# Rescheduled start-up loads (projection weights, bias row, first X tiles) and a reworked final layer-norm tail split between VectorE and GpSimd

A Trainium2 kernel in raw Bass, reviewed for correctness before it was run.

## The reference

~~~python
import numpy as np
import jax
import jax.numpy as jnp
def _softmax(x, axis=-1):
    return jax.nn.softmax(x, axis=axis)
def _gelu(x):
    return jax.nn.gelu(x, approximate=True)
def _silu(x):
    return jax.nn.silu(x)
def _sigmoid(x):
    return jax.nn.sigmoid(x)
def _layernorm(x, axis=-1, eps=1e-05):
    m = jnp.mean(x, axis=axis, keepdims=True)
    v = jnp.var(x, axis=axis, keepdims=True)
    return (x - m) / jnp.sqrt(v + eps)
def _scatter_add(tgt, idx, src, axis=0):
    return tgt.at[idx].add(src)
def _segment_sum(src, seg, n):
    return jax.ops.segment_sum(src, seg, n)
kernel_name = 'mk_seq_postln_d1_jaxref_r4_444ed0'
def setup_inputs(seed: int=0):
    np.random.seed(seed)
    _w = jnp.asarray
    def _L0_attn_setup():
        import jax, jax.numpy as jnp
        import numpy as np
        STAGES = 3
        CAUSAL = True
        def sine_positional_encoding(T, D, dtype=jnp.float32):
            pos = jnp.arange(T, dtype=dtype)[:, None]
            i = jnp.arange(D)[None, :]
            angle = pos / jnp.power(jnp.asarray(10000.0, dtype), (2 * (i // 2)).astype(dtype) / D)
            return jnp.where(i % 2 == 0, jnp.sin(angle), jnp.cos(angle))
        key = jax.random.key(seed)
        kX, kWp, kbp, kWf, kbf = jax.random.split(key, 5)
        B, T, D = (4, 1024, 256)
        X = jax.random.normal(kX, (B, T, D), dtype=jnp.float32)
        Wp = jax.random.normal(kWp, (D, (STAGES + 1) * D), dtype=jnp.float32) / np.sqrt(D)
        bp = jnp.zeros(((STAGES + 1) * D,), dtype=jnp.float32)
        Wf = jax.random.normal(kWf, (D, STAGES * D), dtype=jnp.float32) / np.sqrt(D)
        bf = jnp.zeros((STAGES * D,), dtype=jnp.float32)
        return {'X': X, 'Wp': Wp, 'bp': bp, 'Wf': Wf, 'bf': bf}
    _L0_attn_in = _L0_attn_setup()
    def _L0_ffn_setup():
        import jax, jax.numpy as jnp
        import numpy as np
        DIM = 256
        HIDDEN = 768
        SCALE = 1.0 / 127.0
        def _dequant(w_int, dtype):
            return w_int.astype(dtype) * jnp.asarray(SCALE, dtype)
        key = jax.random.key(seed)
        k_x, k_g, k_u, k_d = jax.random.split(key, 4)
        x = jax.random.normal(k_x, (4, 512, DIM), dtype=jnp.float32)
        w_gate = jax.random.randint(k_g, (HIDDEN, DIM), -127, 128, dtype=jnp.int32)
        w_up = jax.random.randint(k_u, (HIDDEN, DIM), -127, 128, dtype=jnp.int32)
        w_down = jax.random.randint(k_d, (DIM, HIDDEN), -127, 128, dtype=jnp.int32)
        return {'x': x, 'w_gate': w_gate, 'w_up': w_up, 'w_down': w_down}
    _L0_ffn_in = _L0_ffn_setup()
    _d = {'L0_attn_X': _L0_attn_in['X'], 'L0_attn_Wp': _L0_attn_in['Wp'], 'L0_attn_bp': _L0_attn_in['bp'], 'L0_attn_Wf': _L0_attn_in['Wf'], 'L0_attn_bf': _L0_attn_in['bf'], 'L0_ffn_w_gate': _L0_ffn_in['w_gate'], 'L0_ffn_w_up': _L0_ffn_in['w_up'], 'L0_ffn_w_down': _L0_ffn_in['w_down']}
    _x0 = _d['L0_attn_X']
    _d['L0_attn_X'] = jax.random.normal(jax.random.fold_in(jax.random.key(seed), 1), (4, 2048, 256), dtype=_x0.dtype)
    del _x0
    return _d
def reference(L0_attn_X, L0_attn_Wp, L0_attn_bp, L0_attn_Wf, L0_attn_bf, L0_ffn_w_gate, L0_ffn_w_up, L0_ffn_w_down):
    def _L0_attn_ref(X, Wp, bp, Wf, bf):
        import jax, jax.numpy as jnp
        import numpy as np
        STAGES = 3
        CAUSAL = True
        def sine_positional_encoding(T, D, dtype=jnp.float32):
            pos = jnp.arange(T, dtype=dtype)[:, None]
            i = jnp.arange(D)[None, :]
            angle = pos / jnp.power(jnp.asarray(10000.0, dtype), (2 * (i // 2)).astype(dtype) / D)
            return jnp.where(i % 2 == 0, jnp.sin(angle), jnp.cos(angle))
        B, T, D = X.shape
        xp = (jnp.einsum('btd,de->bte', X, Wp) + bp).reshape(B, T, STAGES + 1, D)
        pos = sine_positional_encoding(T, D, X.dtype)
        f = (pos @ Wf + bf).reshape(T, STAGES, D)
        if CAUSAL:
            xp = jnp.concatenate([xp, jnp.zeros_like(xp)], axis=1)
            f = jnp.concatenate([f, jnp.zeros_like(f)], axis=0)
        L = xp.shape[1]
        F = jnp.fft.rfft(f, axis=0)
        y = xp[:, :, 0, :]
        for i in range(STAGES):
            conv = jnp.fft.irfft(jnp.fft.rfft(y, axis=1) * F[None, :, i, :], n=L, axis=1)
            y = conv * xp[:, :, i + 1, :]
        return y[:, :T, :] if CAUSAL else y
    def _L0_ffn_ref(x, w_gate, w_up, w_down):
        import jax, jax.numpy as jnp
        import numpy as np
        DIM = 256
        HIDDEN = 768
        SCALE = 1.0 / 127.0
        def _dequant(w_int, dtype):
            return w_int.astype(dtype) * jnp.asarray(SCALE, dtype)
        wg = _dequant(w_gate, x.dtype)
        wu = _dequant(w_up, x.dtype)
        wd = _dequant(w_down, x.dtype)
        gate = jnp.einsum('bsd,hd->bsh', x, wg)
        up = jnp.einsum('bsd,hd->bsh', x, wu)
        h = jax.nn.silu(gate) * up
        return jnp.einsum('bsh,dh->bsd', h, wd)
    x = L0_attn_X
    x = _layernorm(x + _L0_attn_ref(x, L0_attn_Wp, L0_attn_bp, L0_attn_Wf, L0_attn_bf), axis=-1)
    x = _layernorm(x + _L0_ffn_ref(x, L0_ffn_w_gate, L0_ffn_w_up, L0_ffn_w_down), axis=-1)
    return x
_drawn_inputs = setup_inputs
def setup_inputs(seed=0):
    import zlib
    import numpy as np
    out = dict(_drawn_inputs(seed))
    spreads = {'L0_attn_bp': (0.0, 0.1), 'L0_attn_bf': (0.0, 0.1)}
    factors = {}
    for name, (base, spread) in spreads.items():
        noise = np.random.default_rng([zlib.crc32(name.encode()), seed]).standard_normal(out[name].shape)
        drawn = base * np.exp(spread * noise) if base else spread * noise
        out[name] = jnp.asarray(drawn.astype(out[name].dtype))
    for name, factor in factors.items():
        out[name] = (out[name] * factor).astype(out[name].dtype)
    return out
~~~

## The kernel before

This version passed the check below.

Parts that the change does not touch are left out, as marked.

~~~python
from contextlib import ExitStack
import numpy as np
import concourse.bass as bass
from concourse import mybir
F32 = mybir.dt.float32
F16 = mybir.dt.float16
I32 = mybir.dt.int32
F32R = mybir.dt.float32r
ALU = mybir.AluOpType
ACT = mybir.ActivationFunctionType
P = 128
NB, T, D = 4, 2048, 256
NS = 3
NA = T // P
NG, CG = 4, 64
W = NB * CG
KEEP = 47
NF = P // 2
NU = NS * NG
NE = NA - 1
NQ, CQ = 8, 8
QW = CQ * NB
NSUB, CS = 4, 16
NPAIR = NA // 2
NGATE = NPAIR + 1
TSLOT = 3
XTS = 3
XSS = 4
PBK = 4
KT = D // P
NL = 2 * P
HID = 768
HM = HID // P
NTOK = NB * P
NSEG = 8
EPS = 1e-5
XS = 2.0 ** 10
HS = 2.0 ** -2
QS = 1.0 / 127.0
def program(nc, XT, X, WP, BP, WF, BFC, BFR, POSR, CM, CB, EF, EI, ONES, IDENT, WGT, WUT, WDT, OUT):
    fscr_ap = nc.dram_tensor("filter_rows", [NS * D, NL * 2], F16).ap()
    gate_ap = nc.dram_tensor("gates", [NS, NA, P, NG * W], F32).ap()
    with ExitStack() as ctx:
        def sb(name, shape, dt=F32, scope=ctx):
            return scope.enter_context(nc.sbuf_tensor(name, shape, dt))
        def sem(name):
            return ctx.enter_context(nc.semaphore(name))
        def turned(i):
            return i % 2
        def taps(m):
            return slice(0, P) if turned(m // 2) else slice(P - 1, NL - 1)
        bank = [ctx.enter_context(nc.psum_tensor(f"bank{i}", [P, 512], F32)) for i in range(8)]
        y = sb("y", [P, NG, NA, W])
# ... lines 54 to 59 left out
        bst = sb("bst", [P, 2, NB, 6])
        mv = sb("mv", [P, 2, NB, 2])
        rs = sb("rs", [P, 2, NB])
        nb = sb("nb", [P, 2, NB])
        minus = sb("minus", [P, NB])
        mhalf = sb("mhalf", [P, NB])
        epst = sb("epst", [P, NB])
        tick = sb("tick", [P, 2])
        warm = sb("warm", [P, 1])
        with ExitStack() as ffn:
# ... lines 70 to 73 left out
            zz = sb("zz", [P, NB, D], F32, ffn)
            oo = sb("oo", [P, 2, NB, D], F32, ffn)
        ef = sb("ef", [P, NA, 2, P], F16)
        ei = sb("ei", [P, 2, T])
# ... lines 78 to 92 left out
        xs = sb("xs", [P, XSS, 2, KT, P], F32R)
        bp = sb("bp", [P, (NS + 1) * D])
        posr = sb("posr", [P, 2, 2, P])
        bfc = sb("bfc", [P, NS * D // P])
# ... lines 97 to 105 left out
        with nc.sbuf_tensor("wps", [P, 2, KT, (NS + 1) * D], F32R) as wps:
# ... lines 107 to 109 left out
        junk = yl1[:, 0:NA // NSEG]
        zl = x1[:, 0]
        wg = wq[:, 0].rearrange("p (k h) -> p k h", k=KT)
        wu = wq[:, 1].rearrange("p (k h) -> p k h", k=KT)
# ... lines 114 to 122 left out
        wp_in = [sem(f"wp_in{k}") for k in range(3)]
        bp_in = sem("bp_in")
        s_tab = sem("s_tab")
        s_ones = sem("s_ones")
# ... lines 127 to 135 left out
        xt_in = [sem(f"xt_in{k}") for k in range(XTS)]
        x0_in = [sem(f"x0_in{b}") for b in range(NB)]
        wp_hi = sem("wp_hi")
        wp_lo = sem("wp_lo")
# ... lines 140 to 148 left out
        norm_done = sem("norm_done")
        norm_sum = sem("norm_sum")
        ebits_ready = sem("ebits_ready")
        scale_ready = sem("scale_ready")
        ys_ready = sem("ys_ready")
        yh_ready = sem("yh_ready")
        yl_ready = sem("yl_ready")
        toep_done = sem("toep_done")
        toep_out = sem("toep_out")
        st_done = sem("st_done")
        mult_done = sem("mult_done")
        r_done = sem("r_done")
        z_done = sem("z_done")
        gated = sem("gated")
        id_in = sem("id_in")
        w_in = [sem(f"w_in{k}") for k in range(4)]
        w_cast = sem("w_cast")
        xr_in = [sem(f"xr_in{k}") for k in range(2)]
        x1_ready = sem("x1_ready")
        stats = sem("stats")
        mean_ready = sem("mean_ready")
        var_ready = sem("var_ready")
        neg_ready = sem("neg_ready")
        root_ready = sem("root_ready")
        rstd = sem("rstd")
        const_ready = sem("const_ready")
        x1n_ready = sem("x1n_ready")
        tr_done = sem("tr_done")
        xh_ready = sem("xh_ready")
        xhn_ready = sem("xhn_ready")
        xln_ready = sem("xln_ready")
        xh_in = [sem(f"xh_in{k}") for k in range(2)]
        xl_in = [sem(f"xl_in{k}") for k in range(2)]
        xl_ready = sem("xl_ready")
        g_done = sem("g_done")
        u_done = sem("u_done")
        sg_ready = sem("sg_ready")
        hf_ready = sem("hf_ready")
        hh_ready = sem("hh_ready")
        hl_ready = sem("hl_ready")
        hl_last = sem("hl_last")
        oo_last = sem("oo_last")
        d_done = sem("d_done")
        zz_ready = sem("zz_ready")
        oo_ready = sem("oo_ready")
        out_done = [sem(f"out_done{k}") for k in range(2)]
        xview = X.rearrange("b (a t) d -> t a b d", t=P)
        oview = OUT.rearrange("b (a t) d -> t a b d", t=P)
        w_src = [w[:, h * n:(h + 1) * n] for w, n in ((WGT, 1), (WUT, 1), (WDT, HM // 2)) for h in range(2)]
        NT = NA * NB
        c_bank = (bank[6], bank[7], bank[1])
        def scale(u):
            return scl[:, u % 3:u % 3 + 1].bitcast(F32)
# ... lines 202 to 211 left out
        def add_x(eng, k):
            eng.tensor_tensor(x1[:, k % 2].rearrange("p b (g c) -> p b g c", g=NG),
                              y[:, :, k, :].rearrange("p g (c b) -> p b g c", b=NB),
                              xr[:, k % 2].rearrange("p b (g c) -> p b g c", g=NG), ALU.add).then_inc(x1_ready, 1)
        def turns(k):
            return 16 * ((k + 1) // 2)
# ... lines 218 to 221 left out
        with nc.Block() as block:
            @block.sync
            def _(sp):
                def load_x(m):
                    sp.dma_start(xt[:, m % XTS], XT[:, :, m % NA]).then_inc(xt_in[m % XTS], 16)
                def load_filter(s):
                    u, j = s // NSUB, s % NSUB
                    i, g = u // NG, u % NG
                    src = bass.AP(tensor=fscr_ap.tensor, offset=(i * D + g * CG + j * CS) * (2 * NL),
                                  ap=[[2, P], [2 * NL, CS], [1, 2 * P]])
                    sp.dma_start(toep[:, slot(s)], src).then_inc(toep_in[slot(s)], 16)
                def load_piece(q):
                    src = bass.AP(tensor=fscr_ap.tensor, offset=q * CQ * (2 * NL), ap=[[2, P], [2 * NL, CQ], [1, 2 * P]])
                    sp.dma_start(toep[:, 0, q % 2 * CQ:(q % 2 + 1) * CQ], src).then_inc(piece_in[q % 2], 16)
                def load_gate(u, q):
                    sp.dma_start(gate[:, 4 * q:4 * q + 4], gate_ap[u // NG, 4 * q:4 * q + 4, :, u % NG * W:(u % NG + 1) * W]
                                 .rearrange("a p w -> p a w")).then_inc(gate_in[q], 16)
                def load_rows(k):
                    sp.dma_start(xr[:, k % 2], xview[:, k]).then_inc(xr_in[k % 2], 16)
                def load_weights(e):
                    sp.dma_start(wi[:, e % 4].rearrange("p (k h) -> p k h", k=w_src[e].shape[1]), w_src[e]).then_inc(
                        w_in[e % 4], 16)
                for b in range(NB):
                    sp.dma_start(xt[:, 0, :, b], XT[:, :, 0, b]).then_inc(x0_in[b], 16)
                sp.wait_ge(wp_in[0], 16)
                sp.wait_ge(wp_in[1], 16)
                load_x(1)
                sp.dma_start(wf[:], WF).then_inc(s_wf, 16)
                sp.dma_start(posr[:], POSR).then_inc(s_wf, 16)
                sp.dma_start(bfc[:], BFC).then_inc(s_wf, 16)
                load_x(2)
                for m in range(2 * NA):
                    p, a = m // NA, m % NA
                    if m + XTS < 2 * NA:
                        sp.wait_ge(x_lo, NB * (m + 1))
                        load_x(m + XTS)
                    if m == 3:
                        sp.wait_ge(f_rows, 6)
                        sp.dma_start(fscr_ap.rearrange("(m p) l -> p m l", p=P),
                                     frow.rearrange("p m l h -> p m (l h)")).then_inc(f_stored, 16)
                    if m == 8:
                        sp.wait_ge(f_stored, 16)
                        sp.wait_ge(wp_lo, 3)
                        load_piece(0)
                        load_piece(1)
                    if p == 1 and a in (3, 5, 6, 8, 9, 11):
                        q = (a - 3) // 3 * 2 + (a - 3) % 3 // 2
                        sp.wait_ge(toep_done, q + 1)
                        load_piece(q + 2)
                    if p == 1 and a in (12, 14):
                        sp.wait_ge(toep_done, NQ - 1 + (a - 12) // 2)
                        load_piece(NQ + (a - 12) // 2)
                    if p == 1 and a == 13:
# ... lines 275 to 315 left out
                def store(k):
                    sp.wait_ge(oo_ready, k * NB + NB + 1)
                    sp.dma_start(oview[:, k], oo[:, k % 2]).then_inc(out_done[k % 2], 16)
                def store_half(k, h):
                    sp.wait_ge(oo_ready, k * NB + h + 3)
                    if h:
                        sp.wait_ge(oo_last, 1)
                    sp.dma_start(oview[:, k, 2 * h:2 * h + 2], oo[:, k % 2, 2 * h:2 * h + 2]).then_inc(out_done[k % 2], 16)
                for e in range(4, 6):
                    sp.wait_ge(w_cast, e - 3)
# ... lines 326 to 345 left out
            def _(pe):
# ... lines 347 to 370 left out
                def toeplitz(u, q, part):
# ... lines 372 to 383 left out
                    for c in range(part * CQ // 2, (part + 1) * CQ // 2):
                        lag = toep[:, slot(s) if u else 0, q % 2 * CQ + c, :].rearrange("p (t h) -> p h t", h=2)
                        cols = slice((q * CQ + c) * NB, (q * CQ + c + 1) * NB)
                        dst = b_toep(u, q)[:, c * 64:(c + 1) * 64]
                        pe.matmul(dst, lag[:, 0], yh[u % 2][:, :, cols], start=True, stop=False)
# ... lines 389 to 538 left out
            def _(act):
                def split(n):
                    m, b = n // NB, n % NB
                    if m == 0:
                        act.wait_ge(x0_in[b], 16)
                    elif b == 0:
                        act.wait_ge(xt_in[m % XTS], (m // XTS + (m % XTS > 0)) * 16)
# ... lines 546 to 558 left out
                def high(u, q):
# ... lines 560 to 563 left out
                    if u * NQ + q >= 1:
                        act.wait_ge(yl_ready, u * NQ + q)
                    cols = slice(q * QW, (q + 1) * QW)
                    nc.scalar.activation(b_y[:, :].rearrange("p (a w) -> p a w", w=QW), y[:, u % NG, :, cols], ACT.Copy,
                                         scale=scale(u)).then_inc(ys_ready, 1)
# ... lines 569 to 592 left out
                    if k >= 3:
                        act.wait_ge(xh_in[k % 2], turns(k - 2))
                    nc.scalar.activation(xhn[:, k % 2], x1n[:, k % 3], ACT.Copy, scale=XS).then_inc(xhn_ready, 1)
                def silu(k, m):
                    act.wait_ge(g_done, k * HM + m + 1)
                    if m >= 3 or k >= 1:
                        act.wait_ge(hf_ready, k * HM + m - 2)
                    nc.scalar.activation(sg[:, m % 3, :], b_g[m % 2][:, :], ACT.Silu, scale=QS / XS).then_inc(sg_ready, 1)
                def high_h(k, m):
                    act.wait_ge(hf_ready, k * HM + m + 1)
                    nc.scalar.activation(hh[:, k % 2, m, :], hf[:, m % 3, :], ACT.Copy).then_inc(hh_ready, 1)
                def normalise(dst, src, slot, b, done):
                    nc.scalar.activation(dst[:, b, :], src[:, b, :], ACT.Identity, bias=nb[:, slot, b:b + 1],
                                         scale=rs[:, slot, b:b + 1]).then_inc(done, 1)
                def norm1(k, parts):
                    act.wait_ge(rstd, k + 1 if k < 2 else count1(k - 2))
                    for b in parts:
                        normalise(x1n[:, k % 3], x1[:, k % 2], 0, b, x1n_ready)
                def norm2(k):
                    if k >= 2:
                        act.wait_ge(out_done[k % 2], k // 2 * 16)
                    act.wait_ge(rstd, count2(k + 1))
                    for b in range(NB):
                        normalise(oo[:, k % 2], zz, 1, b, oo_ready)
                act.dma_start(wp[:, 0, 0:512], WP[:, 0, 0:512]).then_inc(wp_in[0], 16)
                act.dma_start(wp[:, 1, 0:512], WP[:, 1, 0:512]).then_inc(wp_in[1], 16)
                act.dma_start(bp[:], BP.partition_broadcast(P)).then_inc(bp_in, 16)
                for n in range(NT):
                    split(n)
                    if n == 0:
                        act.wait_ge(wp_in[0], 16)
                        weights(slice(0, 1), slice(0, 512))
                        act.wait_ge(wp_in[1], 16)
                        weights(slice(1, 2), slice(0, 512))
                        act.dma_start(wp[:, :, 512:1024], WP[:, :, 512:1024]).then_inc(wp_in[2], 16)
                    if n == 6:
                        act.wait_ge(wp_in[2], 16)
                        weights(slice(0, 2), slice(512, 1024))
                        act.dma_start(ones[:], ONES).then_inc(s_ones, 16)
                        act.dma_start(bfr[:], BFR.partition_broadcast(P)).then_inc(s_cm, 16)
                        act.dma_start(cb[:], CB).then_inc(s_cm, 16)
                        act.dma_start(cm[:], CM).then_inc(s_cm, 16)
                    if n == 8:
                        act.wait_ge(f_zero, 1)
                        for m in range(6):
                            act.wait_ge(f_tmp, m + 1)
                            nc.scalar.activation(frow[:, m, taps(m), 0], ftmp[:, m * P:(m + 1) * P],
                                                 ACT.Copy).then_inc(f_hi, 1)
                    if n in (26, 34):
                        act.dma_start(ef[:, (n - 26):(n - 18)], EF[:, (n - 26):(n - 18)]).then_inc(s_tab, 16)
                    if n in (42, 50):
                        h = (n - 42) // 8
                        act.dma_start(ei[:, h], EI[:, h]).then_inc(s_tab, 16)
                    if n % 8 == 7 and n >= 15:
                        first_squares(n // 8 - 1)
                act.wait_ge(wfx_ready, 4 * NS)
                act.wait_ge(f_done, 6)
                for n in range(NT):
                    split(NT + n)
                    if n == 2:
                        first_squares(NSEG - 1)
                    if n % 6 == 1 and 1 <= n // 6 <= NQ:
# ... lines 655 to 706 left out
                for h in range(2):
                    act.wait_ge(rstd, 2 * NA + h)
                    normalise(oo[:, 1], zl, 0, 2 * h, oo_ready)
                    if h == 0:
                        normalise(oo[:, 1], zl, 0, 1, oo_ready)
            @block.vector
            def _(dve):
                def weights(ks, cols, count):
                    dve.wait_ge(wp_hi, count)
                    nc.vector.tensor_tensor(wps[:, 1, ks, cols], wp[:, ks, cols], wps[:, 0, ks, cols].bitcast(F32),
                                            ALU.subtract).then_inc(wp_lo, 1)
                def collect(n):
                    p, m, b = n // NT, n // NB, n % NB
# ... lines 720 to 724 left out
                    if p == 0:
                        nc.vector.tensor_tensor(
                            y[:, :, a, :].rearrange("p g (c b) -> p g c b", b=NB)[:, :, :, b],
                            src[:, 0:D].rearrange("p (g c) -> p g c", g=NG),
                            bp[:, 0:D].rearrange("p (g c) -> p g c", g=NG), ALU.add)
                        nc.vector.tensor_tensor(
                            st[s][:, 0].rearrange("p g (c b) -> p (g c) b", b=NB)[:, :, b],
                            src[:, D:2 * D], bp[:, D:2 * D], ALU.add).then_inc(proj_used, 1)
                    else:
                        nc.vector.tensor_tensor(
                            st[s].rearrange("p s g (c b) -> p (s g c) b", b=NB)[:, :, b],
                            src[:, :], bp[:, 2 * D:4 * D], ALU.add).then_inc(proj_used, 1)
                def factors(u):
                    dve.wait_ge(norm_done, u + 1)
                    nc.vector.tensor_reduce(total[:], b_norm[:, 0:NSEG], mybir.AxisListType.X,
                                            ALU.add).then_inc(norm_sum, 1)
                    dve.wait_ge(norm_sum, u + 1)
                    nc.vector.tensor_scalar(ebits[:], total[:].bitcast(I32), 24, None,
                                            ALU.logical_shift_right).then_inc(ebits_ready, 1)
                    dve.wait_ge(ebits_ready, u + 1)
                    k = u % 3
                    nc.vector.tensor_scalar(scl[:, k:k + 1], ebits[:], -float(1 << 23), float(199 << 23),
                                            ALU.mult, ALU.add)
                    nc.vector.tensor_scalar(iscl[:, k:k + 1], ebits[:], float(1 << 23), float(55 << 23),
                                            ALU.mult, ALU.add).then_inc(scale_ready, 1)
                def multiply(u, k):
                    n = u * NE + k
# ... lines 752 to 754 left out
                    nc.vector.tensor_tensor(
                        prod[:, n % 3].rearrange("p r (c b) -> p r c b", b=NB),
                        b_state[:, 0:W].rearrange("p (c b) -> p c b", b=NB).unsqueeze(1).broadcast_to([P, 2, CG, NB]),
                        wfx[:, u].unsqueeze(3).broadcast_to([P, 2, CG, NB]), ALU.mult).then_inc(mult_done, 1)
                def coefficients(i):
                    dve.wait_ge(c_done, i + 1)
                    if i == 0:
                        dve.wait_ge(s_cm, 48)
                    for r in range(2):
                        rows = slice(r * NF, (r + 1) * NF)
                        for half in (slice(0, NF), slice(NF, P)):
                            nc.vector.scalar_tensor_tensor(
                                out=wfx[half, i * NG:(i + 1) * NG, r, :],
                                in0=bfr[rows, i * D:(i + 1) * D].rearrange("p (g c) -> p g c", c=CG),
                                scalar=cb[rows, turned(i):turned(i) + 1],
                                in1=c_bank[i][rows, 0:D].rearrange("p (g c) -> p g c", c=CG), op0=ALU.mult,
                                op1=ALU.subtract if r == 1 and turned(i) else ALU.add).then_inc(wfx_ready, 1)
                def gather(u, j):
                    m = u * NPAIR + j
# ... lines 774 to 777 left out
                    nc.vector.scalar_tensor_tensor(
                        out=y[:, u % NG, a:a + count, :],
                        in0=b_out[m % 2][:, 0:count * W].rearrange("p (a w) -> p a w", w=W), scalar=unscale(u),
                        in1=y[:, u % NG, a:a + count, :], op0=ALU.mult, op1=ALU.add).then_inc(z_done, 1)
                def low(u, q):
                    dve.wait_ge(yh_ready, u * NQ + q + 1)
                    cols = slice(q * QW, (q + 1) * QW)
                    dve.wait_ge(ys_ready, u * NQ + q + 1)
                    nc.vector.tensor_tensor(
                        yl[u % 2][:, :, cols], b_y[:, :].rearrange("p (a w) -> p a w", w=QW),
                        yh[u % 2][:, :, cols], ALU.subtract).then_inc(yl_ready, 1)
                def row_stats(src, slot, count):
                    for b in range(NB):
# ... lines 791 to 793 left out
                    if count >= 2:
                        dve.wait_ge(rstd, count - 1 if count < 5 or count >= 2 * NA - 2 else count - 2)
                    nc.vector.memset(tick[:, 0:1], 0.0)
                    for b in range(NB):
                        last = nc.vector.bn_aggr(mv[:, slot, b, :], bst[:, slot, b, :])
                    last.then_inc(mean_ready, 1)
                def stats1(k, count):
                    dve.wait_ge(x1_ready, k + 1)
                    row_stats(x1[:, k % 2], 0, count)
                def low_first():
                    for t in range(KT):
                        dve.wait_ge(xh_ready, t + 1)
                        nc.vector.scalar_tensor_tensor(
                            out=xl[:, 0, :, t, :], in0=b_t[t][:, :].rearrange("p (b n) -> p b n", b=NB), scalar=XS,
                            in1=xh[:, 0, :, t, :], op0=ALU.mult, op1=ALU.subtract).then_inc(xl_ready, 1)
                def low_x(k):
                    dve.wait_ge(xhn_ready, k)
                    if k >= 3:
                        dve.wait_ge(xl_in[k % 2], turns(k - 2))
                    nc.vector.scalar_tensor_tensor(out=xln[:, k % 2], in0=x1n[:, k % 3], scalar=XS, in1=xhn[:, k % 2],
                                                   op0=ALU.mult, op1=ALU.subtract).then_inc(xln_ready, 1)
                def product(k, m):
                    dve.wait_ge(u_done, k * HM + m + 1)
# ... lines 817 to 819 left out
                    nc.vector.scalar_tensor_tensor(out=hf[:, m % 3, :], in0=b_u[m % 2][:, :], scalar=HS * QS / XS,
                                                   in1=sg[:, m % 3, :], op0=ALU.mult, op1=ALU.mult).then_inc(hf_ready, 1)
                def sum2_half(k, h):
                    dve.wait_ge(d_done, k * 2 + h + 1)
                    nc.vector.scalar_tensor_tensor(
                        out=(zz if k < NA - 1 else zl)[:, 2 * h:2 * h + 2, :], in0=b_d[h][:, :].rearrange("p (b c) -> p b c", b=2),
                        scalar=QS / HS, in1=x1n[:, k % 3, 2 * h:2 * h + 2, :], op0=ALU.mult,
                        op1=ALU.add).then_inc(zz_ready, 1)
                def sum2(k):
                    dve.wait_ge(oo_ready, k * NB + 1)
                    for h in range(2):
                        sum2_half(k, h)
                def stats2(k, count):
                    dve.wait_ge(zz_ready, k * 2 + 2 + 1)
                    row_stats(zz, 1, count)
                nc.vector.memset(minus[:], -1.0)
                nc.vector.memset(epst[:], EPS)
                nc.vector.memset(mhalf[:], -0.5).then_inc(const_ready, 1)
                dve.sem_inc(zz_ready, 1)
                dve.sem_inc(oo_ready, 1)
                for m in range(0, 6, 4):
                    nc.vector.memset(frow[:, m:m + 2, 0:P - 1, :], 0.0)
                    nc.vector.memset(frow[:, m:m + 2, NL - 1:NL, :], 0.0)
                nc.vector.memset(frow[:, 2:4, P:NL, :], 0.0).then_inc(f_zero, 1)
                weights(slice(0, 1), slice(0, 512), 1)
                weights(slice(1, 2), slice(0, 512), 2)
                dve.wait_ge(bp_in, 16)
                for n in range(NT):
                    if n == 6:
                        weights(slice(0, 2), slice(512, 1024), 3)
                    collect(n)
                    if n == 5:
                        dve.wait_ge(s_wf, 48)
                        for m in range(6):
                            dve.wait_ge(f_done, m // 3 * 3 + 3)
                            nc.vector.tensor_scalar(ftmp[:, m * P:(m + 1) * P], bank[m // 3][:, m % 3 * P:(m % 3 + 1) * P],
                                                    bfc[:, m:m + 1], None, ALU.add).then_inc(f_tmp, 1)
                    if n == 7:
                        for m in range(6):
                            dve.wait_ge(f_hi, m + 1)
                            nc.vector.tensor_tensor(frow[:, m, taps(m), 1], ftmp[:, m * P:(m + 1) * P],
                                                    frow[:, m, taps(m), 0], ALU.subtract).then_inc(f_rows, 1)
                    if 16 <= n < 16 + NS:
                        coefficients(n - 16)
                dve.wait_ge(f_stored, 16)
                for n in range(NT):
                    collect(NT + n)
                    if n == 5:
                        factors(0)
                    if n == 8:
                        factors(1)
                    if n % 6 == 2 and 1 <= n // 6 <= NQ:
                        low(0, n // 6 - 1)
                dve.wait_ge(x_lo, 2 * NT)
                dve.wait_ge(wfx_ready, 4 * NS)
                for u in range(NU + 1):
                    for k in range(NA):
                        if k == 2 and u + 2 < NU:
                            factors(u + 2)
                        if k <= 1 and u >= 1:
                            gather(u - 1, NPAIR - 2 + k)
                        if k >= 5 and k % 2 and u < NU:
                            gather(u, (k - 5) // 2)
                        if k % 2 == 0 and u + 1 < NU:
                            low(u + 1, k // 2)
                        if u < NU and k < NE:
                            multiply(u, k)
                        if u == NU - 1:
                            if k in (5, 10):
                                stats1(k // 5 - 1, k // 5)
                            if k == 12:
                                low_first()
# ... lines 892 to 896 left out
                    if k + 2 < NA:
                        stats1(k + 2, count1(k))
                    product(k, 2)
                    if k >= 1:
                        sum2(k - 1)
                    product(k, 3)
                    if 1 <= k < NA - 1:
                        stats2(k - 1, count2(k))
                    product(k, 4)
                    product(k, 5)
                k = NA - 1
                dve.wait_ge(hh_ready, k * HM + HM)
                nc.vector.tensor_tensor(hl[:, k % 2, HM - 1, :], hf[:, (HM - 1) % 3, :], hh[:, k % 2, HM - 1, :],
                                        ALU.subtract).then_inc(hl_last, 1)
                stats2(k - 1, count2(k))
                for h in range(2):
                    sum2_half(k, h)
                    dve.wait_ge(zz_ready, k * 2 + h + 2)
                    for b in (2 * h, 2 * h + 1):
                        last = nc.vector.bn_stats(bst[:, 0, b, :], zl[:, b, :])
                    last.then_inc(stats, 1)
                    dve.wait_ge(stats, 2 * NA + h)
                    nc.vector.memset(tick[:, 0:1], 0.0)
                    for b in (2 * h, 2 * h + 1):
                        last = nc.vector.bn_aggr(mv[:, 0, b, :], bst[:, 0, b, :])
                    last.then_inc(mean_ready, 1)
                dve.wait_ge(rstd, 2 * NA + 1)
                dve.wait_ge(out_done[1], (NA // 2 - 1) * 16)
                nc.vector.tensor_scalar(oo[:, 1, NB - 1, :], zl[:, NB - 1, :], rs[:, 0, NB - 1:NB], nb[:, 0, NB - 1:NB],
                                        ALU.mult, ALU.add).then_inc(oo_last, 1)
            @block.gpsimd
            def _(pool):
                def apply(u, j):
                    a, count = (0, 1) if j == 0 else (2 * j - 1, 2 if j < NPAIR else 1)
                    if j == 0:
                        pool.wait_ge(toep_out, NQ * (u + 1))
                    else:
                        pool.wait_ge(z_done, u * NPAIR + j)
                    if j % 2 == 0 and j < NPAIR:
                        pool.wait_ge(gate_in[j // 2], (u + 1) * 16)
                    nc.gpsimd.tensor_tensor(y[:, u % NG, a:a + count, :], y[:, u % NG, a:a + count, :],
                                            gate[:, a:a + count, :], ALU.mult).then_inc(gated, 1)
                def add(k):
                    pool.wait_ge(xr_in[k % 2], (k // 2 + 1) * 16)
                    add_x(nc.gpsimd, k)
                def root(slot, count, rows=slice(0, NB)):
                    pool.wait_ge(mean_ready, count)
                    nc.gpsimd.tensor_tensor(rs[:, slot, rows], mv[:, slot, rows, 1], epst[:, rows], ALU.add).then_inc(var_ready, 1)
                    nc.gpsimd.tensor_tensor(nb[:, slot, rows], mv[:, slot, rows, 0], minus[:, rows], ALU.mult).then_inc(neg_ready, 1)
                    pool.wait_ge(var_ready, count)
                    nc.gpsimd.tensor_tensor(rs[:, slot, rows], rs[:, slot, rows], mhalf[:, rows], ALU.pow).then_inc(root_ready, 1)
                    pool.wait_ge(root_ready, count)
                    pool.wait_ge(neg_ready, count)
                    nc.gpsimd.tensor_tensor(nb[:, slot, rows], nb[:, slot, rows], rs[:, slot, rows], ALU.mult).then_inc(rstd, 1)
                def low_h(k, m):
                    pool.wait_ge(hh_ready, k * HM + m + 1)
                    nc.gpsimd.tensor_tensor(hl[:, k % 2, m, :], hf[:, m % 3, :], hh[:, k % 2, m, :],
                                            ALU.subtract).then_inc(hl_ready, 1)
                pool.wait_ge(const_ready, 1)
                for n in range(2 * NT):
                    m, b = n // NB, n % NB
                    src = xt[:, m % XTS][:, :, b, ::-1] if n < NT else xt[:, m % XTS][:, :, b, :]
                    pool.wait_ge(x_hi, n + 1)
                    nc.gpsimd.tensor_tensor(xs[:, n % XSS, 1], src, xs[:, n % XSS, 0].bitcast(F32),
                                            ALU.subtract).then_inc(x_lo, 1)
                for u in range(NU + 1):
                    for k in range(NA):
# ... lines 964 to 969 left out
                        if u == NU - 1 and k in (2, 7, 12):
                            t = k // 5
                            if t == 2:
                                pool.wait_ge(x1n_ready, NB)
                            pool.wait_ge(gated, u * NGATE + (t + 1) // 2 + 1)
                            add(t)
                        if u == NU - 1 and k in (6, 11):
                            root(0, k // 5)
                pool.wait_ge(gated, NU * NGATE)
                for k in range(NA):
                    low_h(k, 0)
                    low_h(k, 1)
                    if k + 2 < NA:
                        pool.wait_ge(x1n_ready, k * NB + 2 * NB)
                        root(0, count1(k))
                    if k + 3 < NA:
                        add(k + 3)
                    low_h(k, 2)
                    low_h(k, 3)
                    if 1 <= k < NA - 1:
                        pool.wait_ge(oo_ready, (k - 1) * NB + 1)
                        root(1, count2(k))
                    low_h(k, 4)
                    if k < NA - 1:
                        low_h(k, 5)
                pool.wait_ge(oo_ready, (NA - 2) * NB + 1)
                root(1, count2(NA - 1))
                root(0, 2 * NA, slice(0, 2))
                root(0, 2 * NA + 1, slice(2, 4))
def tables():
    k = np.arange(P)
    period = np.power(np.float32(10000.0), (2 * k).astype(np.float32) / np.float32(D)).astype(np.float32)
    t = np.arange(T)
    lag_angle = (t[:P, None].astype(np.float32) / period[None, :]).astype(np.float32).astype(np.float64)
    posr = np.stack([np.sin(lag_angle).T, np.cos(lag_angle).T], 1).astype(np.float32)
    rate = 1 / period.astype(np.float64)
    n = NF - KEEP
    even, cheb = (2 * np.arange(n)[::-1] + 1) / (2 * n - 1), np.cos(np.pi * (2 * np.arange(n) + 1) / (4 * n))
    rate_new = np.concatenate([rate[:KEEP], 0.93 * rate[KEEP - 1] * (0.7 * even + 0.3 * cheb / cheb[0])])
    old, new = np.outer(t, rate), np.outer(t, rate_new)
    span = np.concatenate([np.cos(new), np.sin(new)], 1)
    given = np.concatenate([np.sin(old), np.cos(old), np.ones((T, 1))], 1)
    mix = np.linalg.lstsq(span, given, rcond=None)[0]
    cm = mix[:, :2 * P].reshape(P, 2, P).transpose(2, 1, 0).astype(np.float32)
    cb = np.stack([mix[:, -1], np.concatenate([mix[:NF, -1], -mix[NF:, -1]])], 1).astype(np.float32)
    angle = np.outer(t - (T - 1) / 2, rate_new)
    sin, cos = np.sin(angle), np.cos(angle)
    osc = np.concatenate([cos, sin], 1)
    high = osc.astype(np.float16)
    low = (osc - high.astype(np.float64)).astype(np.float16)
    ef = np.stack([high, low], 0).reshape(2, NA, P, P).transpose(2, 1, 0, 3)
    ei = np.stack([np.concatenate([cos, -sin], 1).T, np.concatenate([sin, cos], 1).T], 1).astype(np.float32)
    return np.stack([posr, posr[:, :, ::-1]], 1), cm, cb, np.ascontiguousarray(ef), ei
def kernel(L0_attn_X, L0_attn_Wp, L0_attn_bp, L0_attn_Wf, L0_attn_bf, L0_ffn_w_gate, L0_ffn_w_up, L0_ffn_w_down):
    import concourse.bacc as bacc
    from concourse.bass_utils import run_bass_kernel_spmd
    X = np.asarray(L0_attn_X)
# ... lines 1027 to 1030 left out
    arrays = {
        "XT": X.reshape(NB, NA, P, KT, P).transpose(4, 3, 1, 0, 2),
        "X": X,
        "WP": np.asarray(L0_attn_Wp)[:, cols].reshape(KT, P, (NS + 1) * D).transpose(1, 0, 2),
        "BP": np.asarray(L0_attn_bp)[cols],
        "WF": np.stack([wf[0::2], wf[1::2]], 1),
        "BFC": bf.reshape(NS * D // P, P).T,
# ... lines 1038 to 1046 left out
    for name, a in arrays.items():
        ins[f"in_{name}"] = np.ascontiguousarray(a)
        args.append(nc.dram_tensor(f"in_{name}", a.shape, mybir.dt.from_np(a.dtype), kind="ExternalInput").ap())
    args.append(nc.dram_tensor("out_x", [NB, T, D], F32, kind="ExternalOutput").ap())
# ... lines 1051 to 1054 left out
~~~

## The change

The change shortens both ends of the kernel. At the start, the first X tiles and the first half of the projection weights get the DMA engines to themselves. The bias row is loaded in two halves, and the second weight half and second bias half are deferred until the projection is running. At the end, VectorE adds epsilon to the last tile's variance itself. GpSimd then takes the power first, and VectorE normalises the last batch row as (z - mean) * rstd without waiting for the negated-mean product.

~~~diff
--- before.py
+++ after.py
@@ -171,8 +171,11 @@
         neg_ready = sem("neg_ready")
         root_ready = sem("root_ready")
         rstd = sem("rstd")
         const_ready = sem("const_ready")
+        var_last = sem("var_last")
+        neg_last = sem("neg_last")
+        root_last = sem("root_last")
         x1n_ready = sem("x1n_ready")
         tr_done = sem("tr_done")
         xh_ready = sem("xh_ready")
         xhn_ready = sem("xhn_ready")
@@ -244,8 +247,10 @@
                 for b in range(NB):
                     sp.dma_start(xt[:, 0, :, b], XT[:, :, 0, b]).then_inc(x0_in[b], 16)
                 sp.wait_ge(wp_in[0], 16)
                 sp.wait_ge(wp_in[1], 16)
+                for b in range(NB):
+                    sp.wait_ge(x0_in[b], 16)
                 load_x(1)
                 sp.dma_start(wf[:], WF).then_inc(s_wf, 16)
                 sp.dma_start(posr[:], POSR).then_inc(s_wf, 16)
                 sp.dma_start(bfc[:], BFC).then_inc(s_wf, 16)
@@ -615,18 +620,20 @@
                     for b in range(NB):
                         normalise(oo[:, k % 2], zz, 1, b, oo_ready)
                 act.dma_start(wp[:, 0, 0:512], WP[:, 0, 0:512]).then_inc(wp_in[0], 16)
                 act.dma_start(wp[:, 1, 0:512], WP[:, 1, 0:512]).then_inc(wp_in[1], 16)
-                act.dma_start(bp[:], BP.partition_broadcast(P)).then_inc(bp_in, 16)
                 for n in range(NT):
                     split(n)
                     if n == 0:
                         act.wait_ge(wp_in[0], 16)
                         weights(slice(0, 1), slice(0, 512))
                         act.wait_ge(wp_in[1], 16)
                         weights(slice(1, 2), slice(0, 512))
+                        act.dma_start(bp[:, 0:512], BP[0:512].partition_broadcast(P)).then_inc(bp_in, 16)
+                    if n == 4:
                         act.dma_start(wp[:, :, 512:1024], WP[:, :, 512:1024]).then_inc(wp_in[2], 16)
-                    if n == 6:
+                        act.dma_start(bp[:, 512:1024], BP[512:1024].partition_broadcast(P)).then_inc(bp_in, 16)
+                    if n == 10:
                         act.wait_ge(wp_in[2], 16)
                         weights(slice(0, 2), slice(512, 1024))
                         act.dma_start(ones[:], ONES).then_inc(s_ones, 16)
                         act.dma_start(bfr[:], BFR.partition_broadcast(P)).then_inc(s_cm, 16)
@@ -844,9 +851,9 @@
                 weights(slice(0, 1), slice(0, 512), 1)
                 weights(slice(1, 2), slice(0, 512), 2)
                 dve.wait_ge(bp_in, 16)
                 for n in range(NT):
-                    if n == 6:
+                    if n == 10:
                         weights(slice(0, 2), slice(512, 1024), 3)
                     collect(n)
                     if n == 5:
                         dve.wait_ge(s_wf, 48)
@@ -861,8 +868,9 @@
                                                     frow[:, m, taps(m), 0], ALU.subtract).then_inc(f_rows, 1)
                     if 16 <= n < 16 + NS:
                         coefficients(n - 16)
                 dve.wait_ge(f_stored, 16)
+                dve.wait_ge(bp_in, 32)
                 for n in range(NT):
                     collect(NT + n)
                     if n == 5:
                         factors(0)
@@ -919,12 +927,15 @@
                     nc.vector.memset(tick[:, 0:1], 0.0)
                     for b in (2 * h, 2 * h + 1):
                         last = nc.vector.bn_aggr(mv[:, 0, b, :], bst[:, 0, b, :])
                     last.then_inc(mean_ready, 1)
-                dve.wait_ge(rstd, 2 * NA + 1)
+                    dve.wait_ge(mean_ready, 2 * NA + h)
+                    nc.vector.tensor_scalar(rs[:, 0, 2 * h:2 * h + 2], mv[:, 0, 2 * h:2 * h + 2, 1], EPS, None,
+                                            ALU.add).then_inc(var_last, 1)
+                dve.wait_ge(root_last, 2)
                 dve.wait_ge(out_done[1], (NA // 2 - 1) * 16)
-                nc.vector.tensor_scalar(oo[:, 1, NB - 1, :], zl[:, NB - 1, :], rs[:, 0, NB - 1:NB], nb[:, 0, NB - 1:NB],
-                                        ALU.mult, ALU.add).then_inc(oo_last, 1)
+                nc.vector.tensor_scalar(oo[:, 1, NB - 1, :], zl[:, NB - 1, :], mv[:, 0, NB - 1, 0:1], rs[:, 0, NB - 1:NB],
+                                        ALU.subtract, ALU.mult).then_inc(oo_last, 1)
             @block.gpsimd
             def _(pool):
                 def apply(u, j):
                     a, count = (0, 1) if j == 0 else (2 * j - 1, 2 if j < NPAIR else 1)
@@ -993,10 +1004,17 @@
                     if k < NA - 1:
                         low_h(k, 5)
                 pool.wait_ge(oo_ready, (NA - 2) * NB + 1)
                 root(1, count2(NA - 1))
-                root(0, 2 * NA, slice(0, 2))
-                root(0, 2 * NA + 1, slice(2, 4))
+                pool.wait_ge(mean_ready, 2 * NA)
+                for h in range(2):
+                    rows = slice(2 * h, 2 * h + 2)
+                    pool.wait_ge(var_last, h + 1)
+                    nc.gpsimd.tensor_tensor(rs[:, 0, rows], rs[:, 0, rows], mhalf[:, rows], ALU.pow).then_inc(root_last, 1)
+                    nc.gpsimd.tensor_tensor(nb[:, 0, rows], mv[:, 0, rows, 0], minus[:, rows], ALU.mult).then_inc(neg_last, 1)
+                    pool.wait_ge(root_last, h + 1)
+                    pool.wait_ge(neg_last, h + 1)
+                    nc.gpsimd.tensor_tensor(nb[:, 0, rows], nb[:, 0, rows], rs[:, 0, rows], ALU.mult).then_inc(rstd, 1)
 def tables():
     k = np.arange(P)
     period = np.power(np.float32(10000.0), (2 * k).astype(np.float32) / np.float32(D)).astype(np.float32)
     t = np.arange(T)
~~~

## The check

The check is the build for the chip, then a run in the instruction-level simulator with its race detector on. The run must end, and the outputs must be finite and agree with the reference within bounds. The ways it can end:

A. it passes
B. a data race: two accesses to the same memory (SBUF, PSUM or DRAM) that nothing orders, a PSUM bank conflict among them
C. a semaphore race: a wait that different increments can meet, or an increment or clear that is not ordered with a wait and can change what the wait sees
D. deadlock or hang: instructions wait on each other for ever, whether the build finds the cycle, the simulator stops, or the run times out
E. NaN or inf turns up in an output or on the way
F. wrong values: finite, but they differ from the reference by more than the check allows
G. a read of memory that was never written or still holds another tile's data, or an access out of bounds
H. the build refuses the kernel: no space, an operand or instruction that the hardware rules do not allow, or a check of the builder such as low-precision accumulation
I. the chip stops the program with an error

## The review, before the run

**Bias row, `bp_in` (least trusted).** Before the change one DMA filled `bp`, and one wait for 16 covered it. Now ACT issues two DMAs, each adding 16. `bp[:, 0:512]` goes out at n == 0 and `bp[:, 512:1024]` at n == 4. VectorE waits `dve.wait_ge(bp_in, 16)` before `collect(0)` and `dve.wait_ge(bp_in, 32)` before the second pass.

The wait for 32 is a full total and is sound. The wait for 16 is sound only if the second DMA cannot be in flight until VectorE has passed it, or until all of the first half's 16 have arrived. A DMA's 16 arrives as separate per-engine increments, and the DMA page of the Trainium skill says completion is not FIFO per issuing engine. Eight increments from each half would also make 16.

What holds ACT back at n == 4:
- `split(4)` waits on `xt_in[1]`, a load on the SP queue that has no link to `bp`.
- It must also wait for `xs` slot 0 (XSS = 4). That wait is in lines not shown, and most naturally means PE has finished projection 0.
- Projection 0 needs `x_lo` >= 1 and `wp_lo` >= 2. VectorE raises `wp_lo` in its two `weights` calls, which stand before the `bp_in` wait.
- With PBK = 4 banks, PE first needs `proj_used` at n = 4. ACT inherits `collect(0)` only at `split(8)`, through projection 4.

So at n == 4 ACT can issue the second half while VectorE still waits on the first. No wait on `bp_in` stands between the two issues on ACT. The rest of the kernel avoids this pattern: `wp_in` has three semaphores and `x0_in` four, while `s_wf` and `s_cm` are waited on at their full total of 48. The order would exist only if the hidden `xs` wait were on `proj_used`.

**Second weight half.** ACT's `weights(slice(0, 2), slice(512, 1024))` and VectorE's counterpart both move to n == 10. ACT there needs projections 0–6, and VectorE has already collected 0–9, so there is no cycle. The first pass uses columns 0:512 only. `load_piece` still waits for `wp_lo` 3.

**`s_cm` loads moved to n == 10.** `coefficients` starts at n = 16. A PE wait on `cm` ahead of projection 6 would deadlock. That code is hidden, but such an early place is unlikely.

**SP start.** Extra waits on `x0_in[b]` at 16 read four semaphores already raised by the DMAs just issued. Safe.

**Tail counts.**
- `mean_ready` stands at 31 before the last tile, then 32 and 33. `dve.wait_ge(mean_ready, 2*NA + h)` matches.
- `rstd` stands at 31: 16 slot-0 roots and 15 slot-1 roots. The two new products make 32 and 33, matching ACT's `2 * NA + h`.
- `var_last`, `root_last` and `neg_last` each reach 2, each has one producing engine, and GpSimd's waits are h + 1.
- `oo_ready` reaches 63 and 64 for the two half stores, and `oo_last` is 1, as before.

**Tail buffers.** VectorE now writes `rs[:, 0]`. Its last readers were ACT's `norm1(15)`. `sum2_half(15, h)` waits `d_done`, which follows from those normalised rows. For h = 1 VectorE writes rows 2:4 while GpSimd works on rows 0:2, so the bytes are disjoint. GpSimd's read of `mv` follows `var_last`, which follows `bn_aggr`. VectorE reads `rs[:, 0, 3:4]` after `root_last` 2, and nothing writes it later. Its read of `mv` follows its own `mean_ready` wait. `oo[:, 1, 3]` still waits `out_done[1]` at 112.

**Numerics and shapes.** (z - mean) * rstd equals the former z * rs + nb. `mv[:, 0, NB - 1, 0:1]` and `rs[:, 0, NB - 1:NB]` are both [P, 1] fp32. `BP[0:512]` and `bp[:, 0:512]` agree. The two halves cover 1024 columns, and the second pass reads only 512:1024.

**Build.** Three extra semaphores are the only new resource.

Chances: A 17%, B 6%, C 69%, D 4%, E 0.5%, F 1%, G 1%, H 1%, I 0.5%.

Forecast: C

## The result

The version failed with a semaphore race.

~~~text
SemaphoreRace: Activation (I-7760) increments semaphore 104:bp_in from 16 to 32 and is not ordered after DVE (I-9518)'s wait for it >= 16, which can be met by Activation (I-7749) (incremented it to 16) and also by this update: on hardware the wait may pass after either.
~~~

## The repair

A later version passed the same check. Against the failing version:

~~~diff
--- before.py
+++ after.py
@@ -116,18 +116,19 @@
         st = (st0, toep[:, 2].rearrange("p c l -> p (c l)").bitcast(F32).rearrange("p (s g w) -> p s g w", s=2, g=NG))
         frow = yl0[:].rearrange("p a w -> p (a w)")[:, 0:NS * D // P * NL * 2].rearrange("p (m l h) -> p m l h", h=2, l=NL)
         ftmp = yh1[:].rearrange("p a w -> p (a w)").bitcast(F32)[:, 0:NS * D]
         b_state, b_out, b_y, b_norm = bank[1], bank[4:6], bank[6], bank[7]
         b_proj = bank[2:6]
         b_t, b_g, b_u, b_d = (bank[0], bank[6]), (bank[7], bank[2]), (bank[3], bank[1]), (bank[4], bank[5])
         s_wf = sem("s_wf")
         wp_in = [sem(f"wp_in{k}") for k in range(3)]
         bp_in = sem("bp_in")
+        bp_late = sem("bp_late")
         s_tab = sem("s_tab")
         s_ones = sem("s_ones")
         s_cm = sem("s_cm")
         c_done = sem("c_done")
         f_done = sem("f_done")
         f_zero = sem("f_zero")
         f_tmp = sem("f_tmp")
         f_hi = sem("f_hi")
         f_rows = sem("f_rows")
@@ -625,19 +626,19 @@
                     split(n)
                     if n == 0:
                         act.wait_ge(wp_in[0], 16)
                         weights(slice(0, 1), slice(0, 512))
                         act.wait_ge(wp_in[1], 16)
                         weights(slice(1, 2), slice(0, 512))
                         act.dma_start(bp[:, 0:512], BP[0:512].partition_broadcast(P)).then_inc(bp_in, 16)
                     if n == 4:
                         act.dma_start(wp[:, :, 512:1024], WP[:, :, 512:1024]).then_inc(wp_in[2], 16)
-                        act.dma_start(bp[:, 512:1024], BP[512:1024].partition_broadcast(P)).then_inc(bp_in, 16)
+                        act.dma_start(bp[:, 512:1024], BP[512:1024].partition_broadcast(P)).then_inc(bp_late, 16)
                     if n == 10:
                         act.wait_ge(wp_in[2], 16)
                         weights(slice(0, 2), slice(512, 1024))
                         act.dma_start(ones[:], ONES).then_inc(s_ones, 16)
                         act.dma_start(bfr[:], BFR.partition_broadcast(P)).then_inc(s_cm, 16)
                         act.dma_start(cb[:], CB).then_inc(s_cm, 16)
                         act.dma_start(cm[:], CM).then_inc(s_cm, 16)
                     if n == 8:
                         act.wait_ge(f_zero, 1)
@@ -863,19 +864,19 @@
                                                     bfc[:, m:m + 1], None, ALU.add).then_inc(f_tmp, 1)
                     if n == 7:
                         for m in range(6):
                             dve.wait_ge(f_hi, m + 1)
                             nc.vector.tensor_tensor(frow[:, m, taps(m), 1], ftmp[:, m * P:(m + 1) * P],
                                                     frow[:, m, taps(m), 0], ALU.subtract).then_inc(f_rows, 1)
                     if 16 <= n < 16 + NS:
                         coefficients(n - 16)
                 dve.wait_ge(f_stored, 16)
-                dve.wait_ge(bp_in, 32)
+                dve.wait_ge(bp_late, 16)
                 for n in range(NT):
                     collect(NT + n)
                     if n == 5:
                         factors(0)
                     if n == 8:
                         factors(1)
                     if n % 6 == 2 and 1 <= n // 6 <= NQ:
                         low(0, n // 6 - 1)
                 dve.wait_ge(x_lo, 2 * NT)
~~~

## Which parts matter

Each of these was run through the same check:

- only the part of the repair at lines 125 to 125 (from `s_tab = sem("s_tab")`) of the failing version: failed with a semaphore race, as before
- the repair without its part at lines 634 to 634 (from `act.dma_start(bp[:, 512:1024], BP[512:1024].partition_broadcast(P)).th`) of the failing version: failed with a semaphore race, as before
- the repair without its part at lines 872 to 872 (from `dve.wait_ge(bp_in, 32)`) of the failing version: deadlocked ("DeadlockException: Deadlock detected! / simulate(): machine quiescent with 31 timeline(s) still parked — deadlock: /   core 0 I-1131: parked on DeviceAcquire { device: Engine { engine: PE, component: WAIT_STAGE }, role: OTHER, parts: DeviceParts { mask: 65535, mode: 0 } }")

## Why

**The fault.** The change split the bias load into two DMAs but left both halves on one semaphore. ACT issues `act.dma_start(bp[:, 0:512], BP[0:512].partition_broadcast(P)).then_inc(bp_in, 16)` at n == 0. It issues `act.dma_start(bp[:, 512:1024], BP[512:1024].partition_broadcast(P)).then_inc(bp_in, 16)` at n == 4. VectorE still holds the older wait, `dve.wait_ge(bp_in, 16)`, before its first `collect`.

That wait was sound while `bp_in` had a single DMA, because 16 was the semaphore's whole total. With two DMAs the total is 32, so 16 is an intermediate value. It shows that the first half has landed only if the second DMA cannot add anything before all of the first half's 16 have arrived. The check reports that the second update is not ordered after VectorE's wait.

No printed line gives either order. In the printed lines, ACT issues both DMAs without waiting in between for `bp_in` or for anything that VectorE signals after its `bp_in` wait. Any wait inside `split` for reuse of an `xs` slot is left out, but the tool reports that the second update is not ordered after VectorE's wait.

**The message.** It matches these lines. An ACT update takes `bp_in` "from 16 to 32". It is not ordered after DVE's wait for >= 16, which another ACT update ("incremented it to 16") can also meet. The 16 to 32 step is the second-half DMA, and the 0 to 16 step is the first-half DMA.

The later `dve.wait_ge(bp_in, 32)` asks for the full total and is not the wait named in the message.

**The repair.** It declares `bp_late`, moves the second DMA's increment to it, and replaces the wait for 32 with `dve.wait_ge(bp_late, 16)`. Each semaphore then has one DMA and one wait for that DMA's full 16. Only the first half can meet the early wait and only the second half can meet the late one. This is a cure: the ambiguity is gone, and the second DMA is still issued at n == 4.

**What the runs of parts show.**
- The declaration alone changes nothing; the same race is reported.
- Without the change of the second DMA's increment, the same race is reported. Moving that increment is what removes it.
- Without the change of the late wait, the run deadlocks. `bp_in` now receives only 16, from the DMA at n == 0. VectorE's wait for 32 stands after its first pass and before `collect(NT)`, and no later line on any engine shown increments `bp_in`. VectorE therefore stops there, and engines that need its second-pass work stop behind it. The message names a parked PE instruction, which the evidence does not tie to a source line.

So the change of the late wait does not itself remove the race. It is the counterpart that the moved increment needs.

**Not involved.** The new SP waits on `x0_in`, the move of `weights` and the `s_cm` loads to n == 10, and the whole reworked tail (`var_last`, `root_last`, `neg_last`) are unchanged in the version that passed.

**Not settled.** The left-out wait inside `split` is not known. The result shows the race alone, so nothing is known of the failing version's output values.

## On a chip

The fault could do harm on a chip: the Trainium skill's page "DMA: Bandwidth & Descriptors" states that two DMAs in flight on one semaphore can fill a count of 16 from both, and reports stale partitions seen that way on trn2. Here VectorE could then add unloaded values of `bp[:, 0:512]` on some partitions. How likely that is with these timings is not shown: the second weight load is issued between the two halves, so if both halves use the same SDMA engines, one engine would have to lag another by about its share of that load.

## The review in hindsight

The review named the cause and chose the right letter. The deciding step was to recount `bp_in` after the split and test the smaller wait: "The wait for 16 is sound only if the second DMA cannot be in flight until VectorE has passed it, or until all of the first half's 16 have arrived." It then looked for anything that would hold ACT back at n == 4, and inferred, partly from lines not shown, that the `proj_used` link reaches ACT only later. It marked the left-out `xs` wait as the one thing that could overturn this, which was fair.

Comparing with `wp_in` and `x0_in`, which have one semaphore per DMA, and with `s_wf` and `s_cm`, waited on at their full total, pointed straight at the later repair.

The remark "No wait on `bp_in` stands between the two issues on ACT" is true of the printed lines. The tool's message asks for the second update to be ordered after VectorE's wait, and whether an ACT wait would satisfy the check was not run.

## What to carry to other kernels

When one DMA is split into several, recount every wait on its semaphore: a value that used to be the total becomes an intermediate one. For a wait below the total, check what keeps the later DMA from being issued before the waiting engine has passed it or before all of the increments that it counts have arrived; issuing both from one engine in program order does not give that. Prefer a semaphore for each part, as in the repair here. If the wait is raised to the full total instead, check that issuing the later DMA does not depend on anything that the waiting engine signals after the wait. Change the increment and its matching wait together, since moving only the increment here turned the race into a deadlock.
